# A change to a kernel

A Trainium2 kernel in Tile for eight cores. Each change is traced through the code before it is run; then its result is given, and at the end why.

## The inputs

From the reference program:

~~~python
kernel_name = 'mk_conv_preact_d4_conv_nhwc16_8ad157'
~~~

The reference program's inputs, by name, type and shape, before any split over the cores:

~~~text
x: bfloat16 [4, 32, 32, 16]
L0_conv_M: bfloat16 [32, 32, 1, 32, 32, 1]
L0_conv_W: bfloat16 [32, 32, 1, 32, 32, 1]
L0_conv_G: bfloat16 [32, 32, 3, 3, 16, 16]
L1_conv_M: bfloat16 [32, 32, 1, 32, 32, 1]
L1_conv_W: bfloat16 [32, 32, 1, 32, 32, 1]
L1_conv_G: bfloat16 [32, 32, 3, 3, 16, 16]
L2_conv_W0: bfloat16 [64, 16]
L2_conv_b0: bfloat16 [16]
L2_conv_W1: bfloat16 [80, 16]
L2_conv_b1: bfloat16 [16]
L2_conv_W2: bfloat16 [48, 16]
L2_conv_b2: bfloat16 [16]
L3_conv_M: bfloat16 [32, 32, 1, 32, 32, 1]
L3_conv_Wp: bfloat16 [32, 32, 1, 32, 32, 1]
L3_conv_G: bfloat16 [32, 32, 3, 3, 16, 16]
~~~

## The kernel

This version passes the check below.

~~~python
import numpy as np
import concourse.bass as bass
from concourse import mybir
BF = mybir.dt.bfloat16
F32 = mybir.dt.float32
A = mybir.AluOpType
AF = mybir.ActivationFunctionType
ALL = [list(range(8))]
def input_shard_spec():
    ax = ("core_a", "core_b", "hbm")
    d = {"x": (None, ax, None, None)}
    for l, names in ((0, "MWG"), (1, "MWG"), (3, ("M", "Wp", "G"))):
        for n in names:
            d[f"L{l}_conv_{n}"] = (ax, None, None, None, None, None)
    return d
def consts():
    p = np.arange(128)
    ident = np.eye(128, dtype=np.float32)
    c = p % 16
    pair = ((c[:, None] // 2) == (c[None, :] // 2)) & ((p[:, None] // 16) == (p[None, :] // 16))
    pair = pair.astype(np.float32) / 2048.0
    f, i8 = p // 8, p % 8
    mask1 = (i8[:, None] == np.arange(8)[None, :]).astype(np.float32)
    sel = (f[:, None] == np.arange(16)[None, :]).astype(np.float32)
    return np.concatenate([ident, pair, mask1, sel], axis=1)
def kernel(tc, ins, outs):
    nc = tc.nc
    out = outs[0]
    LAYERS = [("L0_conv_M", "L0_conv_W", "L0_conv_G"), ("L1_conv_M", "L1_conv_W", "L1_conv_G"), ("L3_conv_M", "L3_conv_Wp", "L3_conv_G")]
    cpool = tc.tile_pool(name="cpool", bufs=1)
    wpool = tc.tile_pool(name="wpool", bufs=2)
    work = tc.tile_pool(name="work", bufs=3)
    dram = tc.tile_pool(name="dram", bufs=2, space=bass.MemoryType.DRAM)
    psum = tc.tile_pool(name="psum", bufs=4, space=bass.MemoryType.PSUM)
    with cpool as cp, wpool as wp, work as wk, psum as pp, dram as dp:
        def ps(shape, dt=F32):
            n = 1
            for s in shape[1:]:
                n *= s
            t = pp.tile([128, 4096 // mybir.dt.size(dt)], dt, name="blk", tag="blk")
            v = t[: shape[0], :n]
            if len(shape) == 3:
                v = v.rearrange("p (a b) -> p a b", a=shape[1])
            elif len(shape) == 4:
                v = v.rearrange("p (a b c) -> p a b c", a=shape[1], b=shape[2])
            return v
        cst_np = consts()
        cst_d = nc.inline_tensor(cst_np)
        cst = cp.tile([128, cst_np.shape[1]], F32, name="cst")
        nc.scalar.dma_start(cst[:], cst_d[:, :])
        ident, pair = cst[:, 0:128], cst[:, 128:256]
        mask1, sel = cst[:, 256:264], cst[:, 264:280]
        identb = cp.tile([128, 128], BF, name="identb")
        nc.vector.tensor_copy(identb[:], ident)
        mhalf = cp.tile([128, 1], F32, name="mhalf")
        nc.vector.memset(mhalf[:], -0.5)
        xst = cp.tile([128, 4, 16], F32, name="xst")
        xin = cp.tile([128, 4, 16], BF, name="xin")
        for b in range(4):
            nc.scalar.dma_start(xin[:, b, :], ins["x"][b].rearrange("h w c -> (h w) c"))
        nc.vector.tensor_copy(xst[:], xin[:])
        XF = 1160
        X1 = [cp.tile([128, XF], BF, name=f"X1_{b}") for b in range(4)]
        X2 = [cp.tile([128, XF], BF, name=f"X2_{b}") for b in range(4)]
        for b in range(4):
            nc.vector.memset(X1[b][:].bitcast(mybir.dt.uint32), 0)
            nc.gpsimd.memset(X2[b][:].bitcast(mybir.dt.uint32), 0)
        send = [cp.tile([64, 4, 34], BF, name=f"send{i}") for i in range(2)]
        for i in range(2):
            nc.vector.memset(send[i][:], 0.0)
        inpT = [cp.tile([128, 8, 16], BF, name=f"inpT{b}") for b in range(4)]
        stg = [cp.tile([128, 8, 2], F32, name=f"stg{b}") for b in range(4)]
        g5s = [cp.tile([128, 5, 2048], BF, name=f"g5_{i}") for i in range(2)]
        for i in range(2):
            nc.gpsimd.memset(g5s[i][:, 4, :].bitcast(mybir.dt.uint32), 0)
        def load_layer(li):
            mn, wn, gn = LAYERS[li]
            gt = wp.tile([128, 9, 256], BF, name="gt")
            nc.sync.dma_start(gt[:], ins[gn][:, :, :, :, :, :].rearrange("h w a b c f -> (h w) (a b) (c f)"))
            mt = wp.tile([128, 1024], BF, name="mt")
            nc.scalar.dma_start(mt[:], ins[mn][:, :, :, :, :, :].rearrange("h w a y x d -> (h w) (a y x d)"))
            wd = ins[wn][:, :, :, :, :, :].rearrange("h w a y x d -> (h w) (a y x d)").rearrange("(i t) n -> t i n", t=16)
            wb = wp.tile([128, 16, 1024], BF, name="wb")
            g5 = g5s[li % 2]
            gf = gt[:].rearrange("p t x -> p (t x)")
            cen = gf[:, 1024 : 1024 + 272].rearrange("p (c f) -> p c f", f=17)[:, :, 0]
            nc.vector.tensor_scalar(out=cen, in0=cen, scalar1=-1.0, scalar2=None, op0=A.add)
            gtT = wp.tile([128, 16, 128], BF, name="gtT")
            gtL = wp.tile([128, 4, 128], BF, name="gtL")
            pm = ps([128, 16, 128], BF)
            pl = ps([128, 4, 128], BF)
            for f in range(16):
                nc.tensor.transpose(pm[:, f, :], gf[:, f : f + 2048 : 16], identb[:])
                j = f % 4
                nc.tensor.transpose(pl[32 * j : 32 * j + 16, f // 4, :], gf[:, 2048 + f : 2304 : 16], identb[:])
            nc.scalar.activation(gtT[:], pm, AF.Copy)
            for j in range(4):
                nc.vector.tensor_copy(gtL[32 * j : 32 * j + 16], pl[32 * j : 32 * j + 16])
            gd = dp.tile([9, 16, 16, 128], BF, name="gd")
            nc.sync.dma_start(gd[0:8].rearrange("t c f i -> (t c) f i"), gtT[:])
            for j in range(4):
                nc.sync.dma_start(gd[8, :, j::4, :], gtL[32 * j : 32 * j + 16])
            for p5, h, tap in [(0, 0, 0), (0, 1, 1), (1, 0, 3), (1, 1, 4), (2, 0, 6), (2, 1, 7), (3, 0, 2), (3, 1, 5), (4, 0, 8)]:
                src = gd[tap].rearrange("c f i -> c (f i)").unsqueeze(0).broadcast_to([4, 16, 2048])
                nc.sync.dma_start(g5[h::2, p5, :], src)
            for t in range(16):
                src = wd[t].unsqueeze(0).broadcast_to([16, 8, 1024])
                nc.sync.dma_start(wb[:, t, :], src)
            MT = wp.tile([128, 8, 128], BF, name="MT")
            pmt = ps([128, 8, 128], BF)
            for k in range(8):
                nc.tensor.transpose(pmt[:, k, :], mt[:, 128 * k : 128 * k + 128], identb[:])
            nc.scalar.activation(MT[:], pmt, AF.Copy)
            return dict(wb=wb, g5=g5, MT=MT)
        def exchange(b, k):
            xr = wk.tile([128, 8, 16], F32, name="xr")
            nc.vector.tensor_copy(xr[:], xst[:, b, :].unsqueeze(1).broadcast_to([128, 8, 16]))
            T = ps([128, 128])
            nc.tensor.matmul(T, lhsT=xr[:].rearrange("p r c -> p (r c)"), rhs=ident, start=True, stop=True)
            Tr = wk.tile([128, 128], F32, name="Tr")
            junk = wk.tile([128, 128], BF, name="junks")
            st = wk.tile([128, 2], F32, name="st")
            nc.scalar.activation(Tr[:], T, AF.Copy, accum_out=st[:, 0:1])
            nc.scalar.activation(junk[:], T, AF.Square, accum_out=st[:, 1:2])
            with tc.collective(replica_groups=ALL, shared_outs=[stg[b][:]], sems=1) as cc:
                (r,) = cc.sems
                n = cc.remote_dma_broadcast_einops(stg[b][:], st[:], remote_sem=r, repeat="R p f -> S p R f")
                cc.wait_inc(r, n, acquire=[stg[b][:]])
            sr = wk.tile([128, 2], F32, name="sr")
            nc.vector.tensor_reduce(out=sr[:], in_=stg[b][:].rearrange("p r s -> p s r"), op=A.add, axis=mybir.AxisListType.X)
            pst = ps([128, 2])
            nc.tensor.matmul(pst, lhsT=pair, rhs=sr[:], start=True, stop=True)
            m = wk.tile([128, 2], F32, name="m")
            nc.vector.tensor_copy(m[:], pst)
            v = wk.tile([128, 1], F32, name="v")
            nc.vector.tensor_tensor(out=v[:], in0=m[:, 0:1], in1=m[:, 0:1], op=A.mult)
            nc.vector.tensor_tensor(out=v[:], in0=m[:, 1:2], in1=v[:], op=A.subtract)
            nc.vector.tensor_scalar(out=v[:], in0=v[:], scalar1=0.0, scalar2=1e-5, op0=A.max, op1=A.add)
            rs = wk.tile([128, 1], F32, name="rs")
            nc.gpsimd.tensor_tensor(out=rs[:], in0=v[:], in1=mhalf[:], op=A.pow)
            nb = wk.tile([128, 1], F32, name="nb")
            nc.vector.scalar_tensor_tensor(out=nb[:], in0=m[:, 0:1], scalar=-1.0, in1=rs[:], op0=A.mult, op1=A.mult)
            sb = send[k % 2]
            nc.vector.tensor_scalar(out=sb[:, :, 1:33], in0=Tr[0:64, :].rearrange("p (y x) -> p y x", y=4), scalar1=rs[0:64, :], scalar2=nb[0:64, :], op0=A.mult, op1=A.add)
            pT = ps([128, 16], BF)
            nbuf = wk.tile([16, 128], BF, name="nbuf")
            nc.vector.tensor_scalar(out=nbuf[:], in0=Tr[0:16, :], scalar1=rs[0:16, :], scalar2=nb[0:16, :], op0=A.mult, op1=A.add)
            nc.tensor.transpose(pT, nbuf[:], identb[0:16, 0:16])
            mT = wk.tile([128, 16], BF, name="mT")
            nc.vector.tensor_copy(mT[:], pT)
            sbf = sb[:].rearrange("p y x -> p (y x)")
            dests = [X1[b][0::2, 34 : 34 + 1088], X1[b][1::2, 33 : 33 + 1088], X2[b][0::2, 34 : 34 + 1088], X2[b][1::2, 0:1088]]
            with tc.collective(replica_groups=ALL, shared_outs=[X1[b][:], X2[b][:], inpT[b][:]], sems=1) as cc:
                (r,) = cc.sems
                n = 0
                for d in dests:
                    n += cc.remote_dma_broadcast_einops(d.rearrange("p (R f) -> p R f", R=8), sbf, remote_sem=r, repeat="R p f -> S p R f")
                n += cc.remote_dma_broadcast_einops(inpT[b][:], mT[:], remote_sem=r, repeat="R p f -> S p R f")
                cc.wait_inc(r, n, acquire=[X1[b][:], X2[b][:], inpT[b][:]])
        def conv(b, lw):
            wb, g5, MT = lw["wb"], lw["g5"], lw["MT"]
            acc = wk.tile([128, 16], F32, name="acc")
            for u in range(8):
                blks = [ps([128, 1024]) for _ in range(2)]
                for s in range(5):
                    for r in range(4):
                        t, half = 2 * u + r // 2, r % 2
                        sec = X2[b] if s == 3 else X1[b]
                        off = half * 16 * 34 + (34 * s if s < 3 else 2 if s == 3 else 2 * 34 + 2)
                        rhs = sec[32 * r : 32 * r + 32, off : off + 544].rearrange("p (y x) -> p y x", x=34)[:, :, 0:32]
                        nc.tensor.matmul(
                            blks[r // 2][:, 512 * half : 512 * half + 512],
                            lhsT=g5[32 * r : 32 * r + 32, s, t:2048:16],
                            rhs=rhs, start=(s == 0), stop=(s == 4), tile_position=(32 * r, 0),
                        )
                for q in range(2):
                    t = 2 * u + q
                    if q == 0 or u in (2, 6):
                        jd = wk.tile([128, 1024], BF, name="jd")
                        nc.vector.scalar_tensor_tensor(out=jd[:], in0=blks[q], scalar=0.0, in1=wb[:, t, :], op0=A.min, op1=A.mult, accum_out=acc[:, t : t + 1])
                    else:
                        rl = wk.tile([128, 1024], BF, name="rl")
                        nc.scalar.activation(rl[:], blks[q], AF.Relu, scale=-1.0)
                        pr = wk.tile([128, 1024], BF, name="pr")
                        nc.gpsimd.tensor_tensor(out=pr[:], in0=rl[:], in1=wb[:, t, :], op=A.mult)
                        ja = wk.tile([128, 1024], BF, name="ja")
                        nc.scalar.activation(ja[:], pr[:], AF.Copy, scale=-1.0, accum_out=acc[:, t : t + 1])
            am = wk.tile([128, 8, 16], F32, name="am")
            nc.vector.tensor_tensor(out=am[:], in0=acc[:].unsqueeze(1).broadcast_to([128, 8, 16]), in1=mask1.unsqueeze(2).broadcast_to([128, 8, 16]), op=A.mult)
            po = ps([128, 16])
            for r in range(8):
                nc.tensor.matmul(po, lhsT=MT[:, r, :], rhs=inpT[b][:, r, :], start=(r == 0), stop=False)
            nc.tensor.matmul(po, lhsT=am[:].rearrange("p i t -> p (i t)"), rhs=sel, start=False, stop=True)
            nc.vector.tensor_tensor(out=xst[:, b, :], in0=xst[:, b, :], in1=po, op=A.add)
        every = [cp.tile([128, 8, 16], BF, name=f"every{b}") for b in range(4)]
        def final(b):
            mine = wk.tile([128, 16], BF, name="mine")
            nc.vector.tensor_copy(mine[:], xst[:, b, :])
            with tc.collective(replica_groups=ALL, shared_outs=[every[b][:]], sems=1) as cc:
                (r,) = cc.sems
                n = cc.remote_dma_broadcast_einops(every[b][:], mine[:], remote_sem=r, repeat="R p f -> S p R f")
                cc.wait_inc(r, n, acquire=[every[b][:]])
            nc.sync.dma_start(out[b].rearrange("(r h) w c -> (h w) r c", r=8), every[b][:])
        lw = load_layer(0)
        for b in range(4):
            exchange(b, b)
        for li in range(3):
            nxt = None
            for b in range(4):
                conv(b, lw)
                if li < 2:
                    exchange(b, b)
                else:
                    final(b)
                if b == 0 and li < 2:
                    nxt = load_layer(li + 1)
            lw = nxt
~~~

## The check

Each version is built for the chip and then run in the instruction-level simulator with its race detector on. The run must end, and the outputs must be finite and agree with the reference within bounds. A version can fail by a data race, a semaphore race, a deadlock, NaN or inf, wrong values, a read of memory that it has not written, or a refusal by the build. The simulator fills memory that was never written with NaN and refuses most reads of bytes that still belong to an earlier tile. Tile gives a tile its slot at its first write; tiles of one tag take their slots in the order in which the code first writes them, while other ready work may be reordered; a deadlock over slots is found when the kernel is built.

## Change 1, to the kernel above

~~~diff
--- before.py
+++ after.py
@@ -3,8 +3,10 @@
 from concourse import mybir
 BF = mybir.dt.bfloat16
 F32 = mybir.dt.float32
+U32 = mybir.dt.uint32
 A = mybir.AluOpType
 AF = mybir.ActivationFunctionType
+AX = mybir.AxisListType
 ALL = [list(range(8))]
 def input_shard_spec():
     ax = ("core_a", "core_b", "hbm")
@@ -23,6 +25,25 @@
     mask1 = (i8[:, None] == np.arange(8)[None, :]).astype(np.float32)
     sel = (f[:, None] == np.arange(16)[None, :]).astype(np.float32)
     return np.concatenate([ident, pair, mask1, sel], axis=1)
+def consts2():
+    p = np.arange(128)
+    jb, op = p // 32, (p // 16) % 2
+    sgn = np.where(op == 0, 1.0, -1.0)[:, None]
+    mA = np.stack([jb == 0, jb == 2], 1)
+    mB = np.stack([jb == 1, jb == 3], 1)
+    mC = np.stack([jb < 0, jb == 1], 1)
+    gi, gh = p // 32, (p // 16) % 2
+    gm = (gi[:, None, None] == np.arange(4)[None, :, None]) & (gh[:, None, None] == np.arange(2)[None, None, :])
+    rm = jb[:, None] == np.arange(4)[None, :]
+    j = 8 * jb[:, None, None] + np.arange(8)[None, None, :]
+    m2 = j >= np.arange(32)[None, :, None]
+    parts = [sgn, mA, mB, mC, gm.reshape(128, 8), rm, m2.reshape(128, 256)]
+    return np.concatenate([np.asarray(q, np.float32) for q in parts], axis=1)
+def rowmasks():
+    i, j = np.arange(32)[:, None], np.arange(32)[None, :]
+    fill = np.where(j >= i, 3e38, -1e9)
+    rst = np.where(j > i, 3e38, -3e38)
+    return np.stack([fill, rst], 0).reshape(2, 8, 128).transpose(1, 0, 2).astype(np.float32).copy()
 def kernel(tc, ins, outs):
     nc = tc.nc
     out = outs[0]
@@ -32,8 +53,18 @@
     work = tc.tile_pool(name="work", bufs=3)
     dram = tc.tile_pool(name="dram", bufs=2, space=bass.MemoryType.DRAM)
     psum = tc.tile_pool(name="psum", bufs=4, space=bass.MemoryType.PSUM)
-    with cpool as cp, wpool as wp, work as wk, psum as pp, dram as dp:
+    with cpool as cp, wpool as wp, work as wk, psum as pp, dram as dp, tc.manual_schedule():
+        serial = [0]
+        born = {}
+        def live(v):
+            assert serial[0] - born[id(v)][0] <= 3, serial[0] - born[id(v)][0]
+            return v
         def ps(shape, dt=F32):
+            v = ps_(shape, dt)
+            serial[0] += 1
+            born[id(v)] = (serial[0], v)
+            return v
+        def ps_(shape, dt):
             n = 1
             for s in shape[1:]:
                 n *= s
@@ -44,122 +75,316 @@
             elif len(shape) == 4:
                 v = v.rearrange("p (a b c) -> p a b c", a=shape[1], b=shape[2])
             return v
-        cst_np = consts()
+        pid = nc.partition_id()
+        cst_np, cst2_np = consts(), consts2()
+        rmk_np = rowmasks()
         cst_d = nc.inline_tensor(cst_np)
+        cst2_d = nc.inline_tensor(cst2_np)
+        rmk_d = nc.inline_tensor(rmk_np)
         cst = cp.tile([128, cst_np.shape[1]], F32, name="cst")
-        nc.scalar.dma_start(cst[:], cst_d[:, :])
+        cst2 = cp.tile([128, cst2_np.shape[1]], F32, name="cst2")
+        rmk = cp.tile([128, 2, 128], F32, name="rmk")
         ident, pair = cst[:, 0:128], cst[:, 128:256]
         mask1, sel = cst[:, 256:264], cst[:, 264:280]
+        sgn, mA, mB, mC = cst2[:, 0:1], cst2[:, 1:3], cst2[:, 3:5], cst2[:, 5:7]
+        gmask, rmask, mask2 = cst2[:, 7:15], cst2[:, 15:19], cst2[:, 19:275]
         identb = cp.tile([128, 128], BF, name="identb")
-        nc.vector.tensor_copy(identb[:], ident)
         mhalf = cp.tile([128, 1], F32, name="mhalf")
-        nc.vector.memset(mhalf[:], -0.5)
-        xst = cp.tile([128, 4, 16], F32, name="xst")
+        xst = [cp.tile([128, 16], F32, name=f"xst{b}") for b in range(4)]
         xin = cp.tile([128, 4, 16], BF, name="xin")
-        for b in range(4):
-            nc.scalar.dma_start(xin[:, b, :], ins["x"][b].rearrange("h w c -> (h w) c"))
-        nc.vector.tensor_copy(xst[:], xin[:])
         XF = 1160
         X1 = [cp.tile([128, XF], BF, name=f"X1_{b}") for b in range(4)]
         X2 = [cp.tile([128, XF], BF, name=f"X2_{b}") for b in range(4)]
-        for b in range(4):
-            nc.vector.memset(X1[b][:].bitcast(mybir.dt.uint32), 0)
-            nc.gpsimd.memset(X2[b][:].bitcast(mybir.dt.uint32), 0)
         send = [cp.tile([64, 4, 34], BF, name=f"send{i}") for i in range(2)]
-        for i in range(2):
-            nc.vector.memset(send[i][:], 0.0)
         inpT = [cp.tile([128, 8, 16], BF, name=f"inpT{b}") for b in range(4)]
         stg = [cp.tile([128, 8, 2], F32, name=f"stg{b}") for b in range(4)]
         g5s = [cp.tile([128, 5, 2048], BF, name=f"g5_{i}") for i in range(2)]
-        for i in range(2):
-            nc.gpsimd.memset(g5s[i][:, 4, :].bitcast(mybir.dt.uint32), 0)
-        def load_layer(li):
+        r4s = [cp.tile([128, 8, 32], BF, name=f"r4_{b}") for b in range(4)]
+        rm4s = [cp.tile([128, 33, 8], BF, name=f"rm4_{b}") for b in range(4)]
+        every = [cp.tile([128, 8, 16], BF, name=f"every{b}") for b in range(4)]
+        def load_layer(li, res):
             mn, wn, gn = LAYERS[li]
             gt = wp.tile([128, 9, 256], BF, name="gt")
             nc.sync.dma_start(gt[:], ins[gn][:, :, :, :, :, :].rearrange("h w a b c f -> (h w) (a b) (c f)"))
             mt = wp.tile([128, 1024], BF, name="mt")
-            nc.scalar.dma_start(mt[:], ins[mn][:, :, :, :, :, :].rearrange("h w a y x d -> (h w) (a y x d)"))
+            nc.sync.dma_start(mt[:], ins[mn][:, :, :, :, :, :].rearrange("h w a y x d -> (h w) (a y x d)"))
             wd = ins[wn][:, :, :, :, :, :].rearrange("h w a y x d -> (h w) (a y x d)").rearrange("(i t) n -> t i n", t=16)
-            wb = wp.tile([128, 16, 1024], BF, name="wb")
+            wbs = [wp.tile([128, 1024], BF, name=f"wb{t}") for t in range(16)]
+            def ldw(ts):
+                for t in ts:
+                    nc.sync.dma_start(wbs[t][:], wd[t].unsqueeze(0).broadcast_to([16, 8, 1024]))
             g5 = g5s[li % 2]
+            yield
             gf = gt[:].rearrange("p t x -> p (t x)")
             cen = gf[:, 1024 : 1024 + 272].rearrange("p (c f) -> p c f", f=17)[:, :, 0]
             nc.vector.tensor_scalar(out=cen, in0=cen, scalar1=-1.0, scalar2=None, op0=A.add)
-            gtT = wp.tile([128, 16, 128], BF, name="gtT")
-            gtL = wp.tile([128, 4, 128], BF, name="gtL")
-            pm = ps([128, 16, 128], BF)
-            pl = ps([128, 4, 128], BF)
-            for f in range(16):
-                nc.tensor.transpose(pm[:, f, :], gf[:, f : f + 2048 : 16], identb[:])
-                j = f % 4
-                nc.tensor.transpose(pl[32 * j : 32 * j + 16, f // 4, :], gf[:, 2048 + f : 2304 : 16], identb[:])
-            nc.scalar.activation(gtT[:], pm, AF.Copy)
-            for j in range(4):
-                nc.vector.tensor_copy(gtL[32 * j : 32 * j + 16], pl[32 * j : 32 * j + 16])
-            gd = dp.tile([9, 16, 16, 128], BF, name="gd")
-            nc.sync.dma_start(gd[0:8].rearrange("t c f i -> (t c) f i"), gtT[:])
-            for j in range(4):
-                nc.sync.dma_start(gd[8, :, j::4, :], gtL[32 * j : 32 * j + 16])
-            for p5, h, tap in [(0, 0, 0), (0, 1, 1), (1, 0, 3), (1, 1, 4), (2, 0, 6), (2, 1, 7), (3, 0, 2), (3, 1, 5), (4, 0, 8)]:
-                src = gd[tap].rearrange("c f i -> c (f i)").unsqueeze(0).broadcast_to([4, 16, 2048])
-                nc.sync.dma_start(g5[h::2, p5, :], src)
-            for t in range(16):
-                src = wd[t].unsqueeze(0).broadcast_to([16, 8, 1024])
-                nc.sync.dma_start(wb[:, t, :], src)
+            yield
+            gtT = wp.tile([128, 16, 16, 8], BF, name="gtT")
+            gtL = wp.tile([16, 16, 16, 8], BF, name="gtL")
+            gd = dp.tile([9, 16, 2048], BF, name="gd")
+            for q in range(2):
+                pm = ps([128, 16, 128], BF)
+                for f in range(16):
+                    if q == 0:
+                        nc.tensor.transpose(pm[:, f, :], gf[:, f : f + 2048 : 16], identb[:])
+                    else:
+                        nc.tensor.transpose(pm[0:16, f, :], gf[:, 2048 + f : 2304 : 16], identb[:])
+                    if f == 7 and li:
+                        yield
+                dst, n = (gtT, 128) if q == 0 else (gtL, 16)
+                dv = dst[:].rearrange("p t f i -> p f i t")
+                sv = live(pm).rearrange("p f (i t) -> p f i t", t=16)
+                nc.scalar.activation(dv[:, :, :, 0:8], sv[:n, :, :, 0:8], AF.Copy)
+                live(pm)
+                nc.vector.tensor_copy(dv[:, :, :, 8:16], sv[:n, :, :, 8:16])
+                yield
+                gv = gd[0:8].rearrange("t c x -> (t c) x") if q == 0 else gd[8]
+                for h in range(2):
+                    nc.sync.dma_start(gv[:, 1024 * h : 1024 * h + 1024], dst[:, 8 * h : 8 * h + 8].rearrange("p t f i -> p (t f i)"))
+            for hf in range(2):
+                cs = slice(1024 * hf, 1024 * hf + 1024)
+                for p5, h, tap in [(0, 0, 0), (0, 1, 1), (1, 0, 3), (1, 1, 4), (2, 0, 6), (2, 1, 7), (3, 0, 2), (3, 1, 5), (4, 0, 8)]:
+                    nc.sync.dma_start(g5[h::2, p5, cs], gd[tap][:, cs].unsqueeze(0).broadcast_to([4, 16, 1024]))
+                    if li and h == 1:
+                        yield
+                if hf == 0:
+                    ldw(range(4))
+                yield
+            for t in range(4, 16):
+                ldw([t])
+                if li:
+                    yield
             MT = wp.tile([128, 8, 128], BF, name="MT")
             pmt = ps([128, 8, 128], BF)
             for k in range(8):
                 nc.tensor.transpose(pmt[:, k, :], mt[:, 128 * k : 128 * k + 128], identb[:])
-            nc.scalar.activation(MT[:], pmt, AF.Copy)
-            return dict(wb=wb, g5=g5, MT=MT)
-        def exchange(b, k):
-            xr = wk.tile([128, 8, 16], F32, name="xr")
-            nc.vector.tensor_copy(xr[:], xst[:, b, :].unsqueeze(1).broadcast_to([128, 8, 16]))
+            nc.scalar.activation(MT[:], live(pmt), AF.Copy)
+            res.update(wb=wbs, g5=g5, MT=MT)
+        L2W = {}
+        def load_l2():
+            W0, W1, W2 = ins["L2_conv_W0"], ins["L2_conv_W1"], ins["L2_conv_W2"]
+            b0, b1, b2 = ins["L2_conv_b0"], ins["L2_conv_b1"], ins["L2_conv_b2"]
+            nc.sync.dma_start(cst2[:], cst2_d[:, :])
+            nc.sync.dma_start(rmk[:], rmk_d[bass.ds(pid, 1), :, :].broadcast_to([128, 2, 128]))
+            stb = cp.tile([128, 7, 16], BF, name="stb")
+            for k, src in enumerate([W0[0:32, :], W0[32:64, :], W1[16:48, :], W1[48:80, :], W2[16:48, :]]):
+                nc.sync.dma_start(stb[:, k, :], src.unsqueeze(0).broadcast_to([4, 32, 16]))
+            for k, src in ((5, W1[0:16, :]), (6, W2[0:16, :])):
+                nc.sync.dma_start(stb[:, k, :], src.unsqueeze(0).broadcast_to([8, 16, 16]))
+            bb = cp.tile([128, 2], BF, name="bb")
+            nc.sync.dma_start(bb[:, 0:1], b0[:].unsqueeze(0).broadcast_to([8, 16]).unsqueeze(2))
+            nc.sync.dma_start(bb[:, 1:2], b1[:].unsqueeze(0).broadcast_to([8, 16]).unsqueeze(2))
+            b2t = cp.tile([1, 16], BF, name="b2t")
+            nc.sync.dma_start(b2t[:], b2[:].unsqueeze(0))
+            yield
+            yield
+            yield
+            ones = cp.tile([1, 128], BF, name="ones")
+            nc.vector.memset(ones[:], 1.0)
+            for b in range(4):
+                nc.vector.memset(rm4s[b][:, 32, :], 0.0)
+            bf32 = cp.tile([128, 2], F32, name="bf32")
+            nc.vector.tensor_copy(bf32[:], bb[:])
+            sg = cp.tile([128, 5, 16], BF, name="sg")
+            nc.vector.tensor_scalar(out=sg[:], in0=stb[:, 0:5, :], scalar1=sgn, scalar2=None, op0=A.mult)
+            yield
+            def bc(k):
+                return sg[:, k, :].unsqueeze(1).unsqueeze(1)
+            wr = []
+            for s, k in ((0, 1), (1, 3)):
+                trip = []
+                for n, m in (("A", mA), ("B", mB), ("C", mC)):
+                    w = cp.tile([128, 4, 2, 16], BF, name=f"wr{s}{n}")
+                    nc.vector.tensor_tensor(out=w[:], in0=bc(k).broadcast_to([128, 4, 2, 16]), in1=m.unsqueeze(1).unsqueeze(3).broadcast_to([128, 4, 2, 16]), op=A.mult)
+                    trip.append(w)
+                    yield
+                wr.append(trip)
+            wf = []
+            for s, k in ((0, 0), (1, 2)):
+                w = cp.tile([128, 4, 128], BF, name=f"wf{s}")
+                nc.gpsimd.memset(w[:].bitcast(U32), 0)
+                for i in range(4):
+                    nc.vector.tensor_copy(w[:, i, 32 * i : 32 * i + 32].rearrange("p (a b) -> p a b", a=2), sg[:, k, :].unsqueeze(1).broadcast_to([128, 2, 16]))
+                wf.append(w)
+                yield
+            wg = []
+            gm = gmask.rearrange("p (i n) -> p i n", n=2)
+            for n in range(2):
+                w = cp.tile([128, 4, 2, 16], BF, name=f"wg{n}")
+                nc.vector.tensor_tensor(out=w[:], in0=stb[:, 5, :].unsqueeze(1).unsqueeze(1).broadcast_to([128, 4, 2, 16]), in1=gm[:, :, n].unsqueeze(2).unsqueeze(3).broadcast_to([128, 4, 2, 16]), op=A.mult)
+                wg.append(w)
+                yield
+            L2W.update(wr=wr, wf=wf, wg=wg, w2a=stb[:, 6, :], w2r=sg[:, 4, :], b=bf32, b2=b2t, ones=ones)
+        def bcast(dst_tile, pairs, stream):
+            with tc.collective(replica_groups=ALL, shared_outs=[t[:] for t in dst_tile], sems=1, stream=stream) as cc:
+                (r,) = cc.sems
+                n = 0
+                for d, s in pairs:
+                    n += cc.remote_dma_broadcast_einops(d, s, remote_sem=r, repeat="R p f -> S p R f")
+                cc.wait_inc(r, n, acquire=[t[:] for t in dst_tile])
+        def stats(b, res):
+            xr = wk.tile([128, 8, 16], F32, name=f"xr{b}", bufs=1)
+            nc.vector.tensor_copy(xr[:], xst[b][:].unsqueeze(1).broadcast_to([128, 8, 16]))
+            yield
             T = ps([128, 128])
             nc.tensor.matmul(T, lhsT=xr[:].rearrange("p r c -> p (r c)"), rhs=ident, start=True, stop=True)
-            Tr = wk.tile([128, 128], F32, name="Tr")
-            junk = wk.tile([128, 128], BF, name="junks")
-            st = wk.tile([128, 2], F32, name="st")
-            nc.scalar.activation(Tr[:], T, AF.Copy, accum_out=st[:, 0:1])
+            Tr = wk.tile([128, 128], F32, name=f"Tr{b}", bufs=1)
+            junk = wk.tile([128, 128], BF, name=f"junks{b}", bufs=1)
+            st = wk.tile([128, 2], F32, name=f"st{b}", bufs=1)
+            nc.scalar.activation(Tr[:], live(T), AF.Copy, accum_out=st[:, 0:1])
             nc.scalar.activation(junk[:], T, AF.Square, accum_out=st[:, 1:2])
-            with tc.collective(replica_groups=ALL, shared_outs=[stg[b][:]], sems=1) as cc:
-                (r,) = cc.sems
-                n = cc.remote_dma_broadcast_einops(stg[b][:], st[:], remote_sem=r, repeat="R p f -> S p R f")
-                cc.wait_inc(r, n, acquire=[stg[b][:]])
-            sr = wk.tile([128, 2], F32, name="sr")
-            nc.vector.tensor_reduce(out=sr[:], in_=stg[b][:].rearrange("p r s -> p s r"), op=A.add, axis=mybir.AxisListType.X)
+            bcast([stg[b]], [(stg[b][:], st[:])], b % 2)
+            yield
+            yield
+            yield
+            sr = wk.tile([128, 2], F32, name=f"sr{b}", bufs=1)
+            nc.vector.tensor_reduce(out=sr[:], in_=stg[b][:].rearrange("p r s -> p s r"), op=A.add, axis=AX.X)
+            yield
             pst = ps([128, 2])
             nc.tensor.matmul(pst, lhsT=pair, rhs=sr[:], start=True, stop=True)
-            m = wk.tile([128, 2], F32, name="m")
+            m = wk.tile([128, 2], F32, name=f"m{b}", bufs=1)
             nc.vector.tensor_copy(m[:], pst)
-            v = wk.tile([128, 1], F32, name="v")
+            v = wk.tile([128, 1], F32, name=f"v{b}", bufs=1)
             nc.vector.tensor_tensor(out=v[:], in0=m[:, 0:1], in1=m[:, 0:1], op=A.mult)
             nc.vector.tensor_tensor(out=v[:], in0=m[:, 1:2], in1=v[:], op=A.subtract)
             nc.vector.tensor_scalar(out=v[:], in0=v[:], scalar1=0.0, scalar2=1e-5, op0=A.max, op1=A.add)
-            rs = wk.tile([128, 1], F32, name="rs")
+            rs = wk.tile([128, 1], F32, name=f"rs{b}", bufs=1)
             nc.gpsimd.tensor_tensor(out=rs[:], in0=v[:], in1=mhalf[:], op=A.pow)
-            nb = wk.tile([128, 1], F32, name="nb")
+            yield
+            yield
+            nb = wk.tile([128, 1], F32, name=f"nb{b}", bufs=1)
             nc.vector.scalar_tensor_tensor(out=nb[:], in0=m[:, 0:1], scalar=-1.0, in1=rs[:], op0=A.mult, op1=A.mult)
-            sb = send[k % 2]
+            res.update(Tr=Tr, rs=rs, nb=nb)
+        cnt = [0]
+        def exchange(b):
+            res = {}
+            yield from stats(b, res)
+            Tr, rs, nb = res["Tr"], res["rs"], res["nb"]
+            sb = send[cnt[0] % 2]
+            cnt[0] += 1
             nc.vector.tensor_scalar(out=sb[:, :, 1:33], in0=Tr[0:64, :].rearrange("p (y x) -> p y x", y=4), scalar1=rs[0:64, :], scalar2=nb[0:64, :], op0=A.mult, op1=A.add)
+            nbuf = wk.tile([16, 128], BF, name=f"nbuf{b}", bufs=1)
+            nc.vector.tensor_scalar(out=nbuf[:], in0=Tr[0:16, :], scalar1=rs[0:16, :], scalar2=nb[0:16, :], op0=A.mult, op1=A.add)
+            yield
             pT = ps([128, 16], BF)
-            nbuf = wk.tile([16, 128], BF, name="nbuf")
-            nc.vector.tensor_scalar(out=nbuf[:], in0=Tr[0:16, :], scalar1=rs[0:16, :], scalar2=nb[0:16, :], op0=A.mult, op1=A.add)
             nc.tensor.transpose(pT, nbuf[:], identb[0:16, 0:16])
-            mT = wk.tile([128, 16], BF, name="mT")
+            mT = wk.tile([128, 16], BF, name=f"mT{b}", bufs=1)
             nc.vector.tensor_copy(mT[:], pT)
+            yield
             sbf = sb[:].rearrange("p y x -> p (y x)")
             dests = [X1[b][0::2, 34 : 34 + 1088], X1[b][1::2, 33 : 33 + 1088], X2[b][0::2, 34 : 34 + 1088], X2[b][1::2, 0:1088]]
-            with tc.collective(replica_groups=ALL, shared_outs=[X1[b][:], X2[b][:], inpT[b][:]], sems=1) as cc:
-                (r,) = cc.sems
-                n = 0
-                for d in dests:
-                    n += cc.remote_dma_broadcast_einops(d.rearrange("p (R f) -> p R f", R=8), sbf, remote_sem=r, repeat="R p f -> S p R f")
-                n += cc.remote_dma_broadcast_einops(inpT[b][:], mT[:], remote_sem=r, repeat="R p f -> S p R f")
-                cc.wait_inc(r, n, acquire=[X1[b][:], X2[b][:], inpT[b][:]])
-        def conv(b, lw):
-            wb, g5, MT = lw["wb"], lw["g5"], lw["MT"]
-            acc = wk.tile([128, 16], F32, name="acc")
+            bcast([X1[b], X2[b], inpT[b]], [(d.rearrange("p (R f) -> p R f", R=8), sbf) for d in dests] + [(inpT[b][:], mT[:])], b % 2)
+        def l2(b):
+            res = {}
+            yield from stats(b, res)
+            Tr, rs, nb = res["Tr"], res["rs"], res["nb"]
+            nc.vector.tensor_tensor(out=rs[:], in0=rs[:], in1=sgn, op=A.mult)
+            nc.vector.tensor_tensor(out=nb[:], in0=nb[:], in1=sgn, op=A.mult)
+            s2 = wk.tile([128, 128], BF, name=f"s2{b}", bufs=1)
+            nc.vector.tensor_scalar(out=s2[:], in0=Tr[:], scalar1=rs[:], scalar2=nb[:], op0=A.mult, op1=A.add)
+            nc.vector.tensor_tensor(out=s2[:], in0=s2[:], in1=rmk[:, 0, :], op=A.min)
+            s3 = wk.tile([128, 4, 32], BF, name=f"s3{b}", bufs=1)
+            nc.vector.tensor_tensor_scan(out=s3[:].rearrange("p i j -> p (i j)"), data0=rmk[:, 1, :], data1=s2[:], initial=-1e9, op0=A.min, op1=A.max)
+            yield
+            s4 = wk.tile([128, 4, 8], BF, name=f"s4{b}", bufs=1)
+            for jb in range(4):
+                q = slice(32 * jb, 32 * jb + 32)
+                nc.vector.tensor_copy(s4[q], s3[q, :, 8 * jb : 8 * jb + 8])
+            bcast([r4s[b]], [(r4s[b][:], s4[:].rearrange("p i j -> p (i j)"))], 2)
+            yield
+            yield
+            yield
+            rf = r4s[b][:].rearrange("p r f -> p (r f)")
+            for d in (8, 16, 32, 64, 128):
+                nc.vector.tensor_tensor(out=rf[:, 0 : 256 - d], in0=rf[:, 0 : 256 - d], in1=rf[:, d:256], op=A.max)
+            rm = rm4s[b]
+            nc.vector.tensor_tensor(out=rm[:, 0:32, :].rearrange("p i j -> p (i j)"), in0=rf, in1=mask2, op=A.mult)
+            own = wk.tile([128, 4, 8], BF, name=f"own{b}", bufs=1)
+            nc.vector.tensor_copy(own[:], rm[:, bass.ds(pid * 4, 4), :])
+            F2 = wk.tile([128, 4, 4, 8], BF, name=f"F2{b}", bufs=1)
+            nc.vector.tensor_tensor(out=F2[:], in0=own[:].unsqueeze(2).broadcast_to([128, 4, 4, 8]), in1=rmask.unsqueeze(1).unsqueeze(3).broadcast_to([128, 4, 4, 8]), op=A.mult)
+            yield
+            def dp_mm(s, g):
+                P = ps([128, 2, 512])
+                Wa, Wb_, Wc = L2W["wr"][s]
+                for n in range(2):
+                    pv = P[:, n, 0:289].rearrange("p (k j) -> p k j", j=17)
+                    ks = slice(16 * n, 16 * n + 17)
+                    def fl(w):
+                        return w[:].rearrange("p a b c -> p (a b c)")
+                    nc.tensor.matmul(pv[:, :, 1:9], lhsT=fl(Wa), rhs=rm[:, ks, :], start=True, stop=False)
+                    nc.tensor.matmul(pv[:, :, 9:17], lhsT=fl(Wb_), rhs=rm[:, ks, :], start=False, stop=False)
+                    nc.tensor.matmul(pv[:, :, 0:1], lhsT=fl(Wc), rhs=rm[:, ks, 7:8], start=False, stop=False)
+                    i0, k0 = (0, 1) if n == 0 else (15, 0)
+                    kn = 17 - k0
+                    for i in range(4):
+                        nc.tensor.matmul(
+                            pv[:, k0:17, :], lhsT=L2W["wf"][s][:, i, :],
+                            rhs=F2[:, i].rearrange("p a b -> p (a b)")[:, i0 : i0 + kn].unsqueeze(2).broadcast_to([128, kn, 17]),
+                            start=False, stop=(g is None and i == 3),
+                        )
+                    if g is not None:
+                        nc.tensor.matmul(pv, lhsT=fl(L2W["wg"][n]), rhs=g[:].unsqueeze(2).broadcast_to([128, 17, 17]), start=False, stop=True)
+                return P
+            g = None
+            for s in range(2):
+                P = dp_mm(s, g)
+                yield
+                gm = wk.tile([128, 17], F32, name=f"gm{b}", bufs=1)
+                nc.vector.tensor_reduce(out=gm[:], in_=live(P)[:, :, 0:289].rearrange("p n (k j) -> p j n k", j=17), op=A.max, axis=AX.XY)
+                yield
+                g = wk.tile([128, 17], BF, name=f"g{b}", bufs=1)
+                nc.scalar.activation(g[:], gm[:], AF.Sigmoid, bias=L2W["b"][:, s : s + 1])
+                yield
+            F1 = wk.tile([128, 4, 2, 16], BF, name=f"F1{b}", bufs=1)
+            nc.vector.tensor_tensor(out=F1[:], in0=g[:, 1:17].unsqueeze(1).unsqueeze(1).broadcast_to([128, 4, 2, 16]), in1=gmask.rearrange("p (i n) -> p i n", n=2).unsqueeze(3).broadcast_to([128, 4, 2, 16]), op=A.mult)
+            yield
+            po = ps([128, 16])
+            nc.tensor.matmul(po, lhsT=F1[:].rearrange("p a b c -> p (a b c)"), rhs=L2W["w2a"], start=True, stop=False)
+            nc.tensor.matmul(po, lhsT=F2[:].rearrange("p a b c -> p (a b c)"), rhs=L2W["w2r"], start=False, stop=False)
+            nc.tensor.matmul(po, lhsT=L2W["ones"][:], rhs=L2W["b2"][:], start=False, stop=True)
+            so = wk.tile([128, 16], F32, name=f"so{b}", bufs=1)
+            nc.scalar.activation(so[:], live(po), AF.Sigmoid)
+            yield
+            nc.vector.tensor_tensor(out=xst[b][:], in0=xst[b][:], in1=so[:], op=A.add)
+        def final(b):
+            mine = wk.tile([128, 16], BF, name=f"mine{b}", bufs=1)
+            nc.vector.tensor_copy(mine[:], xst[b][:])
+            bcast([every[b]], [(every[b][:], mine[:])], b % 2)
+            yield
+            nc.sync.dma_start(out[b].rearrange("(r h) w c -> (h w) r c", r=8), every[b][:])
+        chains = []
+        def tick():
+            for c in list(chains):
+                if next(c[0], "end") == "end":
+                    chains.remove(c)
+        def drain(key):
+            while any(c[1] == key for c in chains):
+                tick()
+        def finish_conv(li, b, acc, lw):
+            am = wk.tile([128, 8, 16], F32, name=f"am{b}", bufs=1)
+            nc.vector.tensor_tensor(out=am[:], in0=acc[:].unsqueeze(1).broadcast_to([128, 8, 16]), in1=mask1.unsqueeze(2).broadcast_to([128, 8, 16]), op=A.mult)
+            yield
+            po = ps([128, 16])
+            for r in range(8):
+                nc.tensor.matmul(po, lhsT=lw["MT"][:, r, :], rhs=inpT[b][:, r, :], start=(r == 0), stop=False)
+            nc.tensor.matmul(po, lhsT=am[:].rearrange("p i t -> p (i t)"), rhs=sel, start=False, stop=True)
+            nc.vector.tensor_tensor(out=xst[b][:], in0=xst[b][:], in1=live(po), op=A.add)
+            if li == 1:
+                yield from l2(b)
+            if li < 2:
+                yield from exchange(b)
+            else:
+                yield from final(b)
+        pend = []
+        def flush(keep):
+            while len(pend) > keep:
+                pr, acc, t = pend.pop(0)
+                ja = wk.tile([128, 1024], BF, name="ja")
+                nc.scalar.activation(ja[:], pr[:], AF.Copy, scale=-1.0, accum_out=acc[:, t : t + 1])
+        def conv(li, b, lw):
+            wb, g5 = lw["wb"], lw["g5"]
+            acc = wk.tile([128, 16], F32, name=f"acc{b}", bufs=1)
             for u in range(8):
                 blks = [ps([128, 1024]) for _ in range(2)]
                 for s in range(5):
@@ -170,48 +395,57 @@
                         rhs = sec[32 * r : 32 * r + 32, off : off + 544].rearrange("p (y x) -> p y x", x=34)[:, :, 0:32]
                         nc.tensor.matmul(
                             blks[r // 2][:, 512 * half : 512 * half + 512],
-                            lhsT=g5[32 * r : 32 * r + 32, s, t:2048:16],
+                            lhsT=g5[32 * r : 32 * r + 32, s, 128 * t : 128 * t + 128],
                             rhs=rhs, start=(s == 0), stop=(s == 4), tile_position=(32 * r, 0),
                         )
-                for q in range(2):
+                for q in (1, 0):
                     t = 2 * u + q
                     if q == 0 or u in (2, 6):
                         jd = wk.tile([128, 1024], BF, name="jd")
-                        nc.vector.scalar_tensor_tensor(out=jd[:], in0=blks[q], scalar=0.0, in1=wb[:, t, :], op0=A.min, op1=A.mult, accum_out=acc[:, t : t + 1])
+                        nc.vector.scalar_tensor_tensor(out=jd[:], in0=blks[q], scalar=0.0, in1=wb[t][:], op0=A.min, op1=A.mult, accum_out=acc[:, t : t + 1])
                     else:
                         rl = wk.tile([128, 1024], BF, name="rl")
                         nc.scalar.activation(rl[:], blks[q], AF.Relu, scale=-1.0)
                         pr = wk.tile([128, 1024], BF, name="pr")
-                        nc.gpsimd.tensor_tensor(out=pr[:], in0=rl[:], in1=wb[:, t, :], op=A.mult)
-                        ja = wk.tile([128, 1024], BF, name="ja")
-                        nc.scalar.activation(ja[:], pr[:], AF.Copy, scale=-1.0, accum_out=acc[:, t : t + 1])
-            am = wk.tile([128, 8, 16], F32, name="am")
-            nc.vector.tensor_tensor(out=am[:], in0=acc[:].unsqueeze(1).broadcast_to([128, 8, 16]), in1=mask1.unsqueeze(2).broadcast_to([128, 8, 16]), op=A.mult)
-            po = ps([128, 16])
-            for r in range(8):
-                nc.tensor.matmul(po, lhsT=MT[:, r, :], rhs=inpT[b][:, r, :], start=(r == 0), stop=False)
-            nc.tensor.matmul(po, lhsT=am[:].rearrange("p i t -> p (i t)"), rhs=sel, start=False, stop=True)
-            nc.vector.tensor_tensor(out=xst[:, b, :], in0=xst[:, b, :], in1=po, op=A.add)
-        every = [cp.tile([128, 8, 16], BF, name=f"every{b}") for b in range(4)]
-        def final(b):
-            mine = wk.tile([128, 16], BF, name="mine")
-            nc.vector.tensor_copy(mine[:], xst[:, b, :])
-            with tc.collective(replica_groups=ALL, shared_outs=[every[b][:]], sems=1) as cc:
-                (r,) = cc.sems
-                n = cc.remote_dma_broadcast_einops(every[b][:], mine[:], remote_sem=r, repeat="R p f -> S p R f")
-                cc.wait_inc(r, n, acquire=[every[b][:]])
-            nc.sync.dma_start(out[b].rearrange("(r h) w c -> (h w) r c", r=8), every[b][:])
-        lw = load_layer(0)
+                        nc.gpsimd.tensor_tensor(out=pr[:], in0=rl[:], in1=wb[t][:], op=A.mult)
+                        flush(1)
+                        pend.append((pr, acc, t))
+                    tick()
+            return acc
+        nc.sync.dma_start(cst[:], cst_d[:, :])
         for b in range(4):
-            exchange(b, b)
+            nc.scalar.dma_start(xin[:, b, :], ins["x"][b].rearrange("h w c -> (h w) c"))
+        nc.gpsimd.memset(mhalf[:], -0.5)
+        for i in range(2):
+            nc.vector.memset(send[i][:], 0.0)
+        for b in range(4):
+            (nc.vector if b % 2 else nc.gpsimd).memset(X1[b][:].bitcast(U32), 0)
+            (nc.gpsimd if b % 2 else nc.vector).memset(X2[b][:].bitcast(U32), 0)
+        for i in range(2):
+            nc.gpsimd.memset(g5s[i][:, 4, :].bitcast(U32), 0)
+        nc.vector.tensor_copy(identb[:], ident)
+        for b in range(4):
+            nc.vector.tensor_copy(xst[b][:], xin[:, b, :])
+        lws = [{}, {}, {}]
+        chains.append((load_layer(0, lws[0]), ("W", 0)))
+        for b in range(4):
+            chains.append((exchange(b), ("E", 0, b)))
+        drain(("W", 0))
+        for b in range(4):
+            drain(("E", 0, b))
+        prev = None
         for li in range(3):
-            nxt = None
+            drain(("W", li))
             for b in range(4):
-                conv(b, lw)
-                if li < 2:
-                    exchange(b, b)
-                else:
-                    final(b)
+                drain(("E", li, b))
                 if b == 0 and li < 2:
-                    nxt = load_layer(li + 1)
-            lw = nxt
+                    chains.append((load_layer(li + 1, lws[li + 1]), ("W", li + 1)))
+                if b == 1 and li == 0:
+                    chains.append((load_l2(), ("W2",)))
+                if li == 1 and b == 0:
+                    drain(("W2",))
+                acc = conv(li, b, lws[li])
+                flush(0)
+                chains.append((finish_conv(li, b, acc, lws[li]), ("E", li + 1, b)))
+        while chains:
+            tick()
~~~

### Trace

1. The hunks, in order.
 - Constants: `consts2`, `rowmasks`, `U32` and `AX` are added.
 - Scheduling: `tc.manual_schedule()` keeps written order. `ps` now numbers its PSUM tiles, and `live` asserts an age of at most 3 (tag `blk`, 4 slots of 4096 bytes, two banks each).
 - State: `xst` is split into four tiles, and `r4s`, `rm4s` and `every` are allocated up front. The initial memsets move to the end of the code.
 - `load_layer` becomes a generator. `wb` becomes 16 tiles, `gd` becomes [9,16,2048], and `gtT`/`gtL` are laid out as t, f, i.
 - `load_l2` and `l2` add a new layer, with new `wk` tags per b (bufs=1).
 - `exchange` becomes a generator, and `send[k % 2]` becomes `send[cnt[0] % 2]`.
 - `conv` ticks the chains after each q, and `flush` delays the `ja` pass.
 - The main loop drives everything through `chains`, `tick` and `drain`.

2. Filter layout. The old lhsT was `g5[..., t:2048:16]` over f,i with i = (i8,t). The new one is `128 * t : 128 * t + 128`. The copy `dv = p f i t` from `sv = p f (i t)` puts t outermost, then f, then i. Output row m = 8f+i8 is therefore unchanged, which matches `mask1` and `sel`. The halves `dst[:, 8*h : 8*h+8]` fill columns 1024h to 1024h+1023 of `gd`, and `cs` reads them back by the same cut. For tap 8, `gtL` rows 0-15 come from `pm[0:16]`, which is written before it is read. This is consistent.

3. PSUM slots. Can a chain take a slot whose reader is issued later?
 - `blks` take s and s+1, and `blks[0]` is read after one tick.
 - In conv(1,0), tick 3 runs E(1,3)'s T and W2's pm: s+2 and s+3. That is two, so s+4 is not reached.
 - pm crosses from tick 3 to 4 and from tick 5 to 6, both inside one u, so no `blks` fall between.
 - In `l2`, P of s=0 is allocated in segment 14, at the end of u=6. Two `blks` follow, then `live(P)` in segment 15 sees age 2. The older chain is then in segment 31, which has no `ps`.
 - P of s=1 is in segment 17, after q=1 of u=0, and is read in segment 18 with no `blks` between.
 The assertion holds.

4. Accumulation in `dp_mm`. Each n has its own bank, 289 of 512 columns. The first matmul has start=True on columns 1:9. The following ones write 9:17 and 0:1 with start=False. The Trainium skill's PSUM page says first_mm clears the bits of the whole bank over the written quadrants, and a later matmul overwrites where a bit is clear. Columns 9:17 and 0 are thus overwritten, then the `wf` matmuls add. All 289 columns are defined before the reduce.

5. The row maximum in `l2`: `rf[:, 0:256-d]` takes the max with `rf[:, d:256]`, d = 8 to 128. The output starts where in0 starts and in1 is ahead of it; with ascending order no element is read after being replaced. `tensor_tensor` has no two-port mode that would split the pattern. `rm4s` row 32 is zeroed in `load_l2`, drained by `drain(("W2",))` before conv(1,0), so its use in `ks` is written.

6. `pend`: `flush(1)` leaves at most two `pr` tiles pending, against three buffers, and `flush(0)` precedes `finish_conv`. All 16 `acc` columns are written before `am`.

7. Space, in bytes per partition padded to 32.
 - `cp`: about 75520 (g5 40960, X1 and X2 18688, the rest 15872).
 - `wp`: 99328 (wb 65536, gt 9216, gtT 8192, gtL 8192, mt 4096, MT 4096).
 - `wk`: 39552 (four 2048-byte tags by 3 = 24576, plus 3744 by 4).
 - The sum is 214400. Active memory is 229376. The Trainium skill's SBUF page puts about 208 KiB (212992) as usable once the software descriptor scratch is reserved.
 The sum is 1408 above that approximate figure. No `dma_start` printed here is issued from gpsimd, and the exact budget of this build is not printed. This stays an open risk, not a finding.

8. The `send` buffers. There are two, and the chains share them through `cnt`. How many chains can hold one between write and transfer? The segments of `exchange` are:
 - 1: xr
 - 2: T and the `stg` broadcast
 - 3, 4: empty
 - 5: sr
 - 6: pst to rs
 - 7: empty
 - 8: nb, then the write `sb[:, :, 1:33]` and nbuf
 - 9: pT and mT
 - 10: the broadcast of `sbf`

9. At the start, `chains` holds load_layer(0) and exchange(0) to exchange(3), all unstarted. `tick` advances every chain by one segment. load_layer(0) yields six times (gt, cen, q=0, q=1, hf=0, hf=1) and ends on tick 7, so `drain(("W", 0))` leaves all four exchanges after segment 7. `drain(("E", 0, 0))` does not run chain 0 alone: it calls `tick`, which runs all four.

10. Tick 8 by hand.
 - b=0: cnt 0, writes send[0]; cnt becomes 1.
 - b=1: writes send[1]; cnt becomes 2.
 - b=2: 2 % 2 = 0, writes send[0] over b=0's rows.
 - b=3: writes send[1] over b=1's rows.
 Tick 9 runs the four transposes. Tick 10 issues b=0's broadcast from send[0], which now holds image 2, into X1[0] and X2[0]. b=1 likewise sends image 3. The overwrite is ordered, on one engine and before the broadcast is even written in the program, so dependency tracking sees a legal write followed by a read. No race or stale tile is involved.

11. Does anything restore the data? The next write of X1[0] is the exchange after conv(0,0). conv(0,0) and conv(0,1) therefore convolve images 2 and 3, while `inpT[b]` comes from the per-b `mT` and is right. The mismatch enters `acc`, then `po`, then `xst[0]` and `xst[1]`, and reaches `out`. Values are finite, since the wrong image is also normalised.

12. Later exchanges: chains start 16 ticks apart while write and send are two segments apart, so only the first round collides.

13. Weighing: the overwrite in step 10 is certain on every schedule, because dependency tracking keeps the order in which the writes and the broadcast are written. The space total could stop the build sooner, but its limit is only approximate. The forecast is finite wrong values in images 0 and 1.

Verdict before the run: it gives wrong values (chance of passing: 4 in 100).

### Result

The version was refused by the build.

~~~text
ValueError: Not enough space for pool "work" with 38.625 kb per partition, max_allocated=0 in MemoryType.SB. There was 37.09375 kb per partition left
Pool allocated at kernel.py:56
~~~

## Trying a fix

Step 7 counted it: its 39552 bytes for `wk` are the message's 38.625 kb, against 37.09375 kb (37984 bytes) left, 1568 too many. One `ja` slot frees 4096, since only ACT touches that scratch. The overwrite of steps 8 to 11 needs one `send` per image.

~~~diff
--- before.py
+++ after.py
@@ -96,5 +96,5 @@
         X1 = [cp.tile([128, XF], BF, name=f"X1_{b}") for b in range(4)]
         X2 = [cp.tile([128, XF], BF, name=f"X2_{b}") for b in range(4)]
-        send = [cp.tile([64, 4, 34], BF, name=f"send{i}") for i in range(2)]
+        send = [cp.tile([64, 4, 34], BF, name=f"send{i}") for i in range(4)]
         inpT = [cp.tile([128, 8, 16], BF, name=f"inpT{b}") for b in range(4)]
         stg = [cp.tile([128, 8, 2], F32, name=f"stg{b}") for b in range(4)]
@@ -256,11 +256,9 @@
             nc.vector.scalar_tensor_tensor(out=nb[:], in0=m[:, 0:1], scalar=-1.0, in1=rs[:], op0=A.mult, op1=A.mult)
             res.update(Tr=Tr, rs=rs, nb=nb)
-        cnt = [0]
         def exchange(b):
             res = {}
             yield from stats(b, res)
             Tr, rs, nb = res["Tr"], res["rs"], res["nb"]
-            sb = send[cnt[0] % 2]
-            cnt[0] += 1
+            sb = send[b]
             nc.vector.tensor_scalar(out=sb[:, :, 1:33], in0=Tr[0:64, :].rearrange("p (y x) -> p y x", y=4), scalar1=rs[0:64, :], scalar2=nb[0:64, :], op0=A.mult, op1=A.add)
             nbuf = wk.tile([16, 128], BF, name=f"nbuf{b}", bufs=1)
@@ -381,5 +379,5 @@
             while len(pend) > keep:
                 pr, acc, t = pend.pop(0)
-                ja = wk.tile([128, 1024], BF, name="ja")
+                ja = wk.tile([128, 1024], BF, name="ja", bufs=1)
                 nc.scalar.activation(ja[:], pr[:], AF.Copy, scale=-1.0, accum_out=acc[:, t : t + 1])
         def conv(li, b, lw):
@@ -417,5 +415,5 @@
             nc.scalar.dma_start(xin[:, b, :], ins["x"][b].rearrange("h w c -> (h w) c"))
         nc.gpsimd.memset(mhalf[:], -0.5)
-        for i in range(2):
+        for i in range(4):
             nc.vector.memset(send[i][:], 0.0)
         for b in range(4):
~~~

`wk` falls to 35456 bytes. Two more `send` tiles take 576, leaving 37408, so 1952 remain. All `ja` writes run in order on ACT and nothing reads them, so one slot cannot deadlock. Each image keeps its own `send` until its broadcast, with zero borders set for all four. The PSUM ages do not change. The remaining risk is a fault in the new layer or its collectives that the refusal hid. Chance of passing: 77 in 100.

The patched version passed the check.

The pass confirms that the patched version builds and gives right values; it was not run on a chip. The patch cures the space fault and keeps the change whole. One `ja` slot gives up only spare scratch that ACT fills in order. The `send` hunk was never run alone, so its need is not proven, and "needs one `send` per image" is too strong: sending before reuse would also serve. `jd`, written only on DVE, could shrink too.

## Why change 1 failed

The rule comes from the message: a pool must fit in what the earlier pools leave. The Trainium skill's SBUF page gives the size, about 208 KiB.

Before the change the same count gives 189184 bytes for the three pools, which left room for three slots each of `jd` and `ja`. The change adds 25216: 11200 in `cp` (`cst2`, `rmk`, `r4s`, `rm4s`, the L2 weights), 6144 in `wp` (`gtL` grows from 1024 to 4096 bytes, doubled) and 7872 in "work".

On a chip. The build refuses this version, so no program exists and nothing reaches a chip.

The trace in hindsight. Step 7 had the decisive sum and let it go. It closed with "an open risk, not a finding", on two grounds. One, that the exact budget is not printed, is true but gives no reason to expect more than the page's figure. The other, that no printed `dma_start` is issued from gpsimd, assumes that the scratch is then not reserved. Nothing supported that assumption; the SBUF page subtracts the scratch without such a condition. The message implies a budget of 212832, 160 bytes less than the page's rounded figure; the printed code does not show where those go. Step 13 then ranked a fault of the run above a refusal by the build, which comes first.

The `send` collision of steps 8 to 10 stands in the code as changed: tick 8 makes four writes into two tiles before tick 10 sends any. No run showed it, because the build refused first. The patched version allocates four `send` tiles and picks `send[b]`, so the four opening exchanges no longer share two.

To carry over. When a change adds or enlarges tiles in a kernel near the SBUF limit, a padded sum above about 208 KiB over the SBUF pools that are open together is a finding in itself, and a refusal by the build ranks ahead of any wrong value.
